# A change to a kernel

A Trainium2 kernel in raw Bass. Each change is traced through the code before it is run; then its result is given, and at the end why.

## The inputs

The reference program's inputs, by name, type and shape:

~~~text
x: float32 [3125, 256]
src: int32 [50000]
dst: int32 [50000]
edge_type_8: int32 [50000]
edge_weight: float32 [50000]
node_type_4: int32 [3125]
L0_gnn_W: float32 [256, 256]
L1_gnn_W1: float32 [256, 256]
L1_gnn_b1: float32 [256]
L1_gnn_W2: float32 [256, 256]
L1_gnn_b2: float32 [256]
L1_gnn_eps: float32 [1]
L1_gnn_offset: float32 [256]
L1_gnn_scale: float32 [256]
L2_gnn_Wq: float32 [256, 256]
L2_gnn_bq: float32 [256]
L2_gnn_Wk: float32 [256, 256]
L2_gnn_bk: float32 [256]
L2_gnn_Wv: float32 [256, 256]
L2_gnn_bv: float32 [256]
L3_gnn_k_linears: float32 [4, 256, 256]
L3_gnn_q_linears: float32 [4, 256, 256]
L3_gnn_v_linears: float32 [4, 256, 256]
L3_gnn_a_linears: float32 [4, 256, 256]
L3_gnn_relation_att: float32 [8, 4, 64, 64]
L3_gnn_relation_msg: float32 [8, 4, 64, 64]
L3_gnn_relation_pri: float32 [8, 4]
L3_gnn_skip: float32 [4]
~~~

## The kernel

This version passes the check below. Parts that the changes do not touch are left out, as marked.

~~~python
import concourse.bass as bass
from concourse import mybir
# ... lines 3 to 8 stand in the diff
AX = mybir.AxisListType
P = 128
D = 256
N_NODES, N_EDGES = 3125, 50000
NT = -(-N_NODES // P)
NP = NT * P
PAD_NODE = NP - 1
GT = 7
HALVES = 2
BODY = GT * HALVES
NB = -(-N_EDGES // (P * BODY))
TILES = NB * BODY
EP = TILES * P
CH = 4
ROWS = TILES // CH
NBR = 2 * TILES
BC = 7
BR = NBR // BC
MERGED = EP
ZERO_ROW = EP + NBR
PROWS = ZERO_ROW + 1
NL = 5
BIG = 1.0e30
RELS, TYPES = 8, 4
assert ROWS * CH == TILES and BR * BC == NBR and NT % NL == 0
class Chain:
    def __init__(self, eng, sem, base=0):
        self.eng, self.sem, self.base, self.n = eng, sem, base, 0
    def __call__(self, ins):
        self.n += 1
        ins.then_inc(self.sem, 1)
        self.eng.wait_ge(self.sem, self.base + self.n)
def wait(eng, sem, value):
    if isinstance(value, int) and value <= 0:
        return
    eng.wait_ge(sem, value)
def hold(eng, seen, sem, value):
    wait(eng, sem, value)
    eng.sem_inc(seen, 1)
# ... lines 48 to 52 left out
class Names:
    def __init__(self, nc, stack):
        self.nc, self.stack = nc, stack
    def sb(self, name, shape, dt=F32):
        return self.stack.enter_context(self.nc.sbuf_tensor(name, shape, dt))
    def ps(self, name, shape, dt=F32):
        return self.stack.enter_context(self.nc.psum_tensor(name, shape, dt))
    def sem(self, name):
        handle = self.nc.alloc_semaphore(name=name)
        self.stack.callback(self.nc.release_semaphore, handle)
        self.stack.callback(self.nc.gpsimd.sem_clear, handle)
        return handle
# ... lines 65 to 68 left out
def mid(ap, count):
    return ap.unsqueeze(1).to_broadcast([ap.shape[0], count, ap.shape[1]])
def constants(nc, k):
    with ExitStack() as st:
        a = Names(nc, st)
        s_fill = a.sem("c_fill")
        with nc.Block() as block:
            @block.gpsimd
            def _(pool):
                done = Chain(pool, s_fill)
                nc.gpsimd.iota(k.iota[:, :], [[1, P]], base=0, channel_multiplier=0,
                               allow_small_or_imprecise_dtypes=True)
                pool.memset(k.ident[:, :], 0.0)
# ... lines 82 to 84 left out
                pool.affine_select(out=k.ident[:, :], in_=k.ident[:, :], compare_op=ALU.not_equal, fill=1.0,
                                   base=0, pattern=[[-1, P]], channel_multiplier=1)
                pool.affine_select(out=k.tri[:, :], in_=k.tri[:, :], compare_op=ALU.is_gt, fill=0.0,
                                   base=0, pattern=[[-1, P]], channel_multiplier=1)
                done(pool.affine_select(out=k.tri_hi[:, :], in_=k.tri_hi[:, :], compare_op=ALU.is_gt, fill=0.0,
                                        base=0, pattern=[[1, NT]], channel_multiplier=-1))
                done(nc.gpsimd.tensor_copy(k.ident_bf[:, :], k.ident[:, :]))
def load_rows(sp, rows, source, sem, pad_tile_free):
    full = N_EDGES // P
    c, r = full // ROWS, full % ROWS
    sp.dma_start(rows[:, 0:c, :], source[0:c * ROWS * P].rearrange("(c t e) -> t c e", t=ROWS, e=P)).then_inc(sem, 16)
    sp.dma_start(rows[0:r, c, :], source[c * ROWS * P:full * P].rearrange("(t e) -> t e", e=P)).then_inc(sem, 16)
    sp.dma_start(rows[r:r + 1, c, 0:N_EDGES - full * P],
                 source[full * P:N_EDGES].rearrange("(t e) -> t e", t=1)).then_inc(sem, 16)
def edge_columns(nc, k, other, key, etype, weight):
    with ExitStack() as st:
# ... lines 101 to 105 left out
        turned = a.ps(k.tag + "ec_turned", [P, 4, CH, P])
        s_pad, s_load, s_row, s_turn, s_col, s_store = (a.sem(k.tag + "ec_" + n) for n in
                                                        ("pad", "load", "row", "turn", "col", "store"))
        with nc.Block() as block:
# ... lines 110 to 126 left out
            def _(dve):
                dve.wait_ge(s_load, 16 * 12)
                nc.vector.tensor_copy(rows_f[:, :, :, :], rows_i[:, :, :, :]).then_inc(s_row, 1)
                dve.wait_ge(s_turn, 1)
                done = Chain(dve, s_col)
                for n in range(4):
                    last = nc.vector.tensor_copy(k.rec[:, :, n].rearrange("p (c t) -> p c t", c=CH), turned[:, n, :, 0:ROWS])
# ... lines 134 to 143 left out
            def _(pe):
                pe.wait_ge(s_row, 1)
                for n in range(4):
                    for c in range(CH):
                        source = rows_w[:, c, :] if n == 3 else rows_f[:, n, c, :]
                        last = nc.tensor.transpose(turned[:, n, c, 0:ROWS], source, k.ident[0:ROWS, 0:ROWS])
                last.then_inc(s_turn, 1)
def degrees(nc, k):
    with ExitStack() as st:
# ... lines 153 to 156 left out
        s_hot, s_used, s_free, s_tot, s_pre, s_v, s_t, s_tt = (a.sem(k.tag + "dg_" + n) for n in
                                                 ("hot", "used", "free", "tot", "pre", "v", "t", "tt"))
        deg = a.sb(k.tag + "dg_deg", [NT, P])
        incl = a.sb(k.tag + "dg_incl", [NT, P])
        before = a.ps(k.tag + "dg_before", [NT, 1])
        ends = a.sb(k.tag + "dg_ends", [NT, 4, P])
        ei = a.sb(k.tag + "dg_ei", [NT, 8, P], I32)
        ef = a.sb(k.tag + "dg_ef", [NT, 8, P])
        turned = a.ps(k.tag + "dg_turned", [P, 2, 32])
        with nc.Block() as block:
            @block.vector
            def _(dve):
                def body(b):
                    for h in range(HALVES):
                        cols = bass.ds(b * BODY + h * GT, GT)
                        wait(dve, s_free, b * 2 + (h - 1))
                        nc.vector.tensor_tensor(hot_hi[:, h, :, :], mid(k.iota[:, 0:NT], GT), bcast(k.hi_col[:, cols], NT), ALU.is_equal)
                        nc.vector.tensor_tensor(hot_lo[:, h, :, :], mid(k.iota[:, :], GT), bcast(k.lo_col[:, cols], P), ALU.is_equal).then_inc(s_hot, 1)
                repeat(dve, NB, body)
                dve.wait_ge(s_used, 1)
                done = Chain(dve, s_v)
                done(nc.vector.tensor_copy(deg[:, :], hist[:, :]))
                done(nc.vector.memset(ef[:, 0, :], 0.0))
                done(nc.vector.tensor_tensor_scan(incl[:, :], ef[:, 0, :], deg[:, :], 0.0, ALU.add, ALU.add))
                dve.sem_inc(s_tot, 1)
                dve.wait_ge(s_pre, 1)
                e0, e1 = ends[:, 0, :], ends[:, 1, :]
                done(nc.vector.tensor_scalar(e1, incl[:, :], before[:, 0:1], None, ALU.add))
                done(nc.vector.tensor_tensor(e0, e1, deg[:, :], ALU.subtract))
                done(nc.vector.tensor_copy(k.first_pos[:, :], e0))
                done(nc.vector.tensor_scalar(ends[:, 2, :], e1, 1.0, 0.0, ALU.subtract, ALU.max))
# ... lines 188 to 192 left out
                done(nc.vector.tensor_scalar(ei[:, 5, :], ei[:, 1, :], P - 1, None, ALU.bitwise_and))
                done(nc.vector.tensor_copy(ef[:, 3:6, :], ei[:, 3:6, :]))
                t0, t1, tail = ef[:, 3, :], ef[:, 4, :], ef[:, 5, :]
                last, same, none, inside, across = (ef[:, n, :] for n in (6, 7, 0, 1, 2))
                done(nc.vector.tensor_scalar(last, tail, 0.0, None, ALU.is_equal))
                done(nc.vector.tensor_tensor(same, t0, t1, ALU.is_equal))
                done(nc.vector.tensor_scalar(inside, t0, float(P), float(P - 1), ALU.mult, ALU.add))
                done(nc.vector.tensor_tensor(inside, inside, e0, ALU.subtract))
                done(nc.vector.tensor_tensor(inside, inside, last, ALU.mult))
                done(nc.vector.tensor_tensor(inside, inside, e0, ALU.add))
                done(nc.vector.tensor_scalar(across, t1, 2.0, float(MERGED), ALU.mult, ALU.add))
                done(nc.vector.tensor_tensor(across, across, last, ALU.add))
                done(nc.vector.tensor_tensor(inside, inside, across, ALU.subtract))
                done(nc.vector.tensor_tensor(inside, inside, same, ALU.mult))
                done(nc.vector.tensor_tensor(inside, inside, across, ALU.add))
                done(nc.vector.tensor_scalar(none, deg[:, :], 0.0, None, ALU.is_equal))
                done(nc.vector.tensor_scalar(across, inside, -1.0, float(ZERO_ROW), ALU.mult, ALU.add))
                done(nc.vector.tensor_tensor(across, across, none, ALU.mult))
                done(nc.vector.tensor_tensor(inside, inside, across, ALU.add))
                dve.sem_inc(s_t, 1)
                dve.wait_ge(s_tt, 1)
                done(nc.vector.tensor_copy(k.sum_row[:, :], turned[:, 0, 0:NT]))
                done(nc.vector.tensor_copy(k.deg[:, :], turned[:, 1, 0:NT]))
            @block.tensor
            def _(pe):
                nc.tensor.matmul(hist[:, :], k.zeros_bf[:, 0:NT], k.zeros_bf[:, :], start=True, stop=False)
                def body(b):
                    for h in range(HALVES):
                        pe.wait_ge(s_hot, b * 2 + (h + 1))
                        for j in range(GT):
                            last = nc.tensor.matmul(hist[:, :], hot_hi[:, h, j, :], hot_lo[:, h, j, :],
                                                    start=False, stop=False)
                        last.then_inc(s_free, 1)
                repeat(pe, NB, body)
                nc.tensor.matmul(hist[:, :], k.zeros_bf[:, 0:NT], k.zeros_bf[:, :], start=False, stop=True).then_inc(s_used, 1)
                pe.wait_ge(s_tot, 1)
                nc.tensor.matmul(before[:, :], k.tri_hi[0:NT, 0:NT], incl[:, P - 1:P], start=True, stop=True).then_inc(s_pre, 1)
                pe.wait_ge(s_t, 1)
                nc.tensor.transpose(turned[:, 0, 0:NT], ef[:, 1, :], k.ident[0:NT, 0:NT])
                nc.tensor.transpose(turned[:, 1, 0:NT], deg[:, :], k.ident[0:NT, 0:NT]).then_inc(s_tt, 1)
def ranks(nc, k):
    with ExitStack() as st:
# ... lines 235 to 242 stand in the diff
        part = a.sb(k.tag + "rk_part", [P, 2, 2 * GT])
        index = a.sb(k.tag + "rk_index", [P, 2, GT], I32)
        rec_ring = a.sb(k.tag + "rk_rec_ring", [P, 2, GT, 4])
        table = a.ps(k.tag + "rk_table", [NT, GT + 1, P])
        picked = [a.ps(k.tag + f"rk_picked{h}", [P, 8, P]) for h in range(2)]
# ... lines 248 to 255 stand in the diff
                def body(b):
                    for h in range(HALVES):
                        wait(sp, s_free, b * 2 + (h - 1))
                        sp.dma_start(key_row[:, h, :], k.key_pad[bass.ds(b * (BODY * P) + h * GT * P, GT * P)]
                                     .partition_broadcast(P)).then_inc(s_row[h], 16)
# ... lines 261 to 275 stand in the diff
                        dve.sem_inc(s_hot, 1)
                        done(nc.vector.tensor_copy(key_ring[:, h, :], k.key_col[:, cols]))
                        dve.wait_ge(s_row[h], b * 16 + 16)
                        for j in range(GT):
                            done(nc.vector.scalar_tensor_tensor(
# ... lines 281 to 286 stand in the diff
                                out=junk[:, j, :], in0=picked[h][:, j, :], scalar=1.0, in1=hot_lo[:, h, j, :],
                                op0=ALU.mult, op1=ALU.mult, accum_out=part[:, h, GT + j:GT + j + 1]))
                        wait(dve, s_scat[h], b * (16 * GT))
                        done(nc.vector.tensor_copy(rec_ring[:, h, :, :], k.rec[:, cols, :]))
                        done(nc.vector.tensor_tensor(index[:, h, :], part[:, h, 0:GT], part[:, h, GT:2 * GT], ALU.add))
                        dve.sem_inc(s_index, 1)
                    assert done.n == PER
                repeat(dve, NB, body)
            @block.scalar
            def _(act):
# ... lines 297 to 303 stand in the diff
            @block.tensor
            def _(pe):
                def body(b):
                    for h in range(HALVES):
                        pe.wait_ge(s_hot, b * 2 + (h + 1))
                        for j in range(GT):
# ... lines 310 to 329 stand in the diff
            def _(pool):
                limit = pool.snap(pool.to_reg(EP - 1))
                def body(b):
                    for h in range(HALVES):
                        pool.wait_ge(s_index, b * 2 + (h + 1))
                        pool.sem_inc(s_seen, 1)
                        for j in range(GT):
                            pool.indirect_dma_start(k.rec_sorted, bass.IndirectOffsetOnAxis(ap=index[:, h, j:j + 1], axis=0),
                                                    rec_ring[:, h, j, :], None, bounds_check=limit, oob_is_err=False).then_inc(s_scat[h], 16)
                repeat(pool, NB, body)
                for h in range(HALVES):
                    pool.wait_ge(s_scat[h], 16 * GT * NB)
def edge_meta(nc, k):
    with ExitStack() as st:
        a = Names(nc, st)
        rows = a.sb(k.tag + "em_rows", [ROWS, CH, P, 4])
        start = a.sb(k.tag + "em_start", [ROWS, CH, P])
        pos = a.sb(k.tag + "em_pos", [ROWS, CH, P])
        slot = a.sb(k.tag + "em_slot", [ROWS, CH, P])
        last = a.sb(k.tag + "em_last", [ROWS, CH, P])
        reset = a.sb(k.tag + "em_reset", [ROWS, 2, CH, P])
        rel = a.sb(k.tag + "em_rel", [ROWS, CH, P])
        ends = a.sb(k.tag + "em_ends", [ROWS, CH, 2])
        zero = a.sb(k.tag + "em_zero", [ROWS, P])
        key = a.sb(k.tag + "em_key", [P, NBR])
        turned = [a.ps(k.tag + f"em_turned{n}", [P, CH, P]) for n in range(6)]
        s_load, s_v, s_rows, s_turn, s_store, s_key = (a.sem(k.tag + "em_" + n) for n in ("load", "v", "rows", "turn", "store", "key"))
        src, dst, typ, wgt = (rows[:, :, :, n] for n in range(4))
        with nc.Block() as block:
            @block.sync
            def _(sp):
# ... lines 361 to 363 left out
                for n in range(2 if k.attention else 0):
                    for heads in (8, 4):
                        for c in range(CH):
                            sp.dma_start(k.resets[n][heads][c * ROWS:(c + 1) * ROWS, :, :], mid(reset[:, n, c, :], heads)).then_inc(s_store, 16)
# ... lines 368 to 371 left out
            def _(dve):
                done = Chain(dve, s_v)
# ... lines 374 to 377 left out
                done(nc.vector.tensor_tensor(last[:, :, :], start[:, :, :], mid(k.iota[0:ROWS, :], CH), ALU.mult))
                for c in range(CH):
                    done(nc.vector.tensor_tensor_scan(pos[:, c, :], zero[:, :], last[:, c, :], 0.0, ALU.add, ALU.max))
                done(nc.vector.tensor_tensor(last[:, :, :], dst, dst[:, :, P - 1:P].to_broadcast([ROWS, CH, P]), ALU.is_equal))
                done(nc.vector.tensor_scalar(slot[:, :, :], pos[:, :, :], -1.0, float(P - 1), ALU.mult, ALU.add))
                done(nc.vector.tensor_tensor(slot[:, :, :], slot[:, :, :], last[:, :, :], ALU.mult))
                done(nc.vector.tensor_tensor(slot[:, :, :], slot[:, :, :], pos[:, :, :], ALU.add))
# ... lines 385 to 390 left out
                done(nc.vector.tensor_tensor(rel[:, :, :], rel[:, :, :], src, ALU.add))
                dve.sem_inc(s_rows, 1)
                dve.wait_ge(s_turn, 1)
                for out, n in ((k.slot, 0), (k.weight, 1), (k.other_idx, 2)) + (((k.start, 3), (k.key_idx, 4), (k.rel_idx, 5)) if k.attention else ()):
                    done(nc.vector.tensor_copy(out[:, :].rearrange("p (c t) -> p c t", c=CH), turned[n][:, :, 0:ROWS]))
# ... lines 396 to 398 left out
                if k.attention:
                    nc.vector.tensor_scalar(k.cut[:, 0, :], k.keep[0:8, :], 1.0, BIG, ALU.subtract, ALU.mult)
                    nc.vector.memset(k.cut[:, 1, NBR - 1:NBR], -BIG)
                    done(nc.vector.tensor_scalar(k.cut[:, 1, 0:NBR - 1], k.keep[0:8, 1:NBR], 1.0, BIG, ALU.subtract, ALU.mult))
            @block.tensor
            def _(pe):
                pe.wait_ge(s_rows, 1)
                for n, q in enumerate((slot[:, :, :], wgt, src, start[:, :, :], dst, rel[:, :, :])):
                    for c in range(CH):
                        ins = nc.tensor.transpose(turned[n][:, c, 0:ROWS], q[:, c, :], k.ident[0:ROWS, 0:ROWS])
                ins.then_inc(s_turn, 1)
class Shared:
    def __init__(self, a):
        self.iota, self.ident, self.tri, self.tri_hi = (
            a.sb(n, [P, w]) for n, w in (("iota", P), ("ident", P), ("tri", P), ("tri_hi", NT)))
# ... lines 414 to 418 left out
        self.iota, self.ident, self.tri, self.tri_hi = k.iota, k.ident, k.tri, k.tri_hi
# ... lines 420 to 440 left out
        o.first_pos = t.sb(tag + "first_pos", [NT, P])
# ... lines 442 to 446 left out
def sum_edges(nc, k, tag, table, partial, weighted):
    with ExitStack() as st:
        a = Names(nc, st)
        got = a.sb(tag + "got", [P, 2, GT, D])
        hot = a.sb(tag + "hot", [P, 2, GT, P])
# ... lines 452 to 455 left out
        s_out = [a.sem(f"{tag}s_out{h}") for h in range(2)]
        s_idx, s_seen, s_hot, s_v, s_acc, s_sums = (a.sem(tag + n) for n in ("s_idx", "s_seen", "s_hot", "s_v", "s_acc", "s_sums"))
        with nc.Block() as block:
# ... lines 459 to 461 left out
                def body(b):
                    for h in range(HALVES):
                        hold(pool, s_seen, s_acc, b * BODY + (h - 1) * GT)
                        nc.gpsimd.tensor_copy(idx[:, h, :], k.other_idx[:, bass.ds(b * BODY + h * GT, GT)]).then_inc(s_idx, 1)
                        hold(pool, s_seen, s_idx, b * 2 + (h + 1))
                        for j in range(GT):
                            pool.indirect_dma_start(got[:, h, j, :], None, table, bass.IndirectOffsetOnAxis(ap=idx[:, h, j:j + 1], axis=0),
                                                    bounds_check=limit, oob_is_err=False).then_inc(s_got[h], 16)
                repeat(pool, NB, body)
            @block.vector
            def _(dve):
                def body(b):
                    for h in range(HALVES):
                        cols = bass.ds(b * BODY + h * GT, GT)
                        wait(dve, s_acc, b * BODY + (h - 1) * GT)
                        ins = nc.vector.tensor_tensor(hot[:, h, :, :], mid(k.iota[:, :], GT), bcast(k.slot[:, cols], P), ALU.is_equal)
                        if weighted:
                            ins.then_inc(s_v, 1)
                            dve.wait_ge(s_v, b * 2 + (h + 1))
                            ins = nc.vector.tensor_tensor(hot[:, h, :, :], hot[:, h, :, :], bcast(k.weight[:, cols], P), ALU.mult)
                        ins.then_inc(s_hot, 1)
                repeat(dve, NB, body)
            @block.tensor
            def _(pe):
                def body(b):
                    for h in range(HALVES):
                        pe.wait_ge(s_hot, b * 2 + (h + 1))
                        pe.wait_ge(s_got[h], b * (16 * GT) + 16 * GT)
                        for j in range(GT):
                            wait(pe, s_sums, b * BODY + ((h - 1) * GT + j + 1))
                            nc.tensor.matmul(acc[j][:, 0:D], hot[:, h, j, :], got[:, h, j, :], start=True, stop=True).then_inc(s_acc, 1)
                repeat(pe, NB, body)
            @block.scalar
            def _(act):
                def body(b):
                    for h in range(HALVES):
                        wait(act, s_out[h], b * 16)
                        for j in range(GT):
                            act.wait_ge(s_acc, b * BODY + (h * GT + j + 1))
                            nc.scalar.copy(sums[:, h, j, :], acc[j][:, 0:D]).then_inc(s_sums, 1)
# ... lines 502 to 504 left out
                def body(b):
                    for h in range(HALVES):
                        sp.wait_ge(s_sums, b * BODY + (h + 1) * GT)
                        sp.dma_start(partial[bass.ds(b * (BODY * P) + h * GT * P, GT * P), :].rearrange("(t s) w -> s t w", s=P),
                                     sums[:, h, :, :]).then_inc(s_out[h], 16)
# ... lines 510 to 512 left out
def attend_edges(nc, k, tag, table, main_idx, limit_rows, own, heads, scale, partial):
# ... lines 514 to 516 left out
    with ExitStack() as st:
# ... lines 518 to 520 left out
        hot = a.sb(tag + "hot", [P, 2, GT, P])
# ... lines 522 to 532 left out
        s_out = [a.sem(f"{tag}s_out{h}") for h in range(2)]
        s_cut = [a.sem(f"{tag}s_cut{h}") for h in range(2)]
        s_idx, s_seen, s_v, s_read, s_score, s_flip, s_segmax, s_back, s_diff, s_exp, s_val, s_acc, s_sums = (
            a.sem(tag + "s_" + n) for n in ("idx", "seen", "v", "read", "score", "flip", "segmax", "back", "diff", "exp",
                                            "val", "acc", "sums"))
        with nc.Block() as block:
# ... lines 539 to 542 left out
                def body(b):
                    for h in range(HALVES):
                        cols = bass.ds(b * BODY + h * GT, GT)
                        hold(pool, s_seen, s_val, b * 2 + (h - 1))
                        nc.gpsimd.tensor_copy(idx[:, h, 0, :], main_idx[:, cols]).then_inc(s_idx, 1)
                        nc.gpsimd.tensor_copy(idx[:, h, 1, :], k.key_idx[:, cols]).then_inc(s_idx, 1)
                        hold(pool, s_seen, s_idx, b * 4 + (2 * h + 2))
                        for j in range(GT):
                            pool.indirect_dma_start(got[:, h, j, :], None, table, bass.IndirectOffsetOnAxis(ap=idx[:, h, 0, j:j + 1], axis=0),
                                                    bounds_check=limit, oob_is_err=False).then_inc(s_got[h], 16)
                            pool.indirect_dma_start(mine[:, h, j, :], None, own, bass.IndirectOffsetOnAxis(ap=idx[:, h, 1, j:j + 1], axis=0),
                                                    bounds_check=own_limit, oob_is_err=False).then_inc(s_got[h], 16)
                repeat(pool, NB, body)
            @block.sync
            def _(sp):
                def body(b):
                    for h in range(HALVES):
                        wait(sp, s_segmax, b * 2 + (h - 1))
                        for n in range(2):
                            sp.dma_start(cuts[:, h, n, :], k.resets[n][heads].rearrange("t h e -> (t h) e")[bass.ds(b * (BODY * heads) + h * GT * heads, HT), :]).then_inc(s_cut[h], 16)
                repeat(sp, NB, body)
            @block.vector
            def _(dve):
                PER = 2 * 8
                def body(b):
                    done = Chain(dve, s_v, b * PER)
                    for h in range(HALVES):
# ... lines 570 to 573 left out
                        dve.sem_inc(s_score, 1)
                        wait(dve, s_acc, b * BODY + (h - 1) * GT)
# ... lines 576 to 580 left out
                        dve.sem_inc(s_segmax, 1)
                        dve.wait_ge(s_back, b * 2 + (h + 1))
                        done(nc.vector.tensor_tensor(diff[:, h, :], score[:, h, :], flip[:, 2 + h, 0:HT], ALU.subtract))
                        dve.sem_inc(s_diff, 1)
# ... lines 585 to 590 left out
                        dve.sem_inc(s_val, 1)
# ... lines 592 to 594 left out
            def _(pe):
                def products(b, h):
                    pe.wait_ge(s_val, b * 2 + (h + 1))
                    for j in range(GT):
                        wait(pe, s_sums, b * BODY + ((h - 1) * GT + j + 1))
                        nc.tensor.matmul(acc[j][:, 0:W], hot[:, h, j, :], val[:, h, j, :], start=True, stop=True).then_inc(s_acc, 1)
                def body(b):
                    for h in range(HALVES):
                        hold(pe, s_read, s_score, b * 2 + (h + 1))
                        nc.tensor.transpose(flip[0:HT, h, :], score[:, h, :], k.ident[:, :]).then_inc(s_flip, 1)
                        hold(pe, s_read, s_segmax, b * 2 + (h + 1))
                        nc.tensor.transpose(flip[:, 2 + h, 0:HT], segmax[:, h, :], k.ident[0:HT, 0:HT]).then_inc(s_back, 1)
                        products(b, h)
                repeat(pe, NB, body)
            @block.scalar
            def _(act):
                def body(b):
                    for h in range(HALVES):
                        act.wait_ge(s_diff, b * 2 + (h + 1))
                        nc.scalar.activation(val[:, h, :, D:D + heads], diff[:, h, :].rearrange("p (t h) -> p t h", h=heads),
                                             ACT.Exp, scale=scale).then_inc(s_exp, 1)
                        wait(act, s_out[h], b * 16)
                        for j in range(GT):
                            act.wait_ge(s_acc, b * BODY + (h * GT + j + 1))
                            nc.scalar.copy(sums[:, h, j, :], acc[j][:, 0:W]).then_inc(s_sums, 1)
                        act.wait_ge(s_sums, b * BODY + (h + 1) * GT)
                        act.dma_start(partial[bass.ds(b * (BODY * P) + h * GT * P, GT * P), :].rearrange("(t s) w -> s t w", s=P),
                                      sums[:, h, :, :]).then_inc(s_out[h], 16)
# ... lines 623 to 625 left out
def merge(nc, k, tag, partial, heads, scale):
    W = D + 2 * heads
    with ExitStack() as st:
# ... lines 629 to 633 left out
        pick = a.sb(tag + "pick", [8, 2, P]) if heads else None
# ... lines 635 to 637 left out
        turn = [a.ps(f"{tag}turn{n}", [P, 2, 512]) for n in range(4 if heads else 2)]
        s_load, s_zero, s_turn, s_cols, s_v, s_f, s_scaled, s_total, s_back, s_rows, s_store, s_pick, s_exp, s_fac = (
            a.sem(tag + n) for n in ("load", "zero", "turn", "cols", "v", "f", "scaled", "total", "back", "rows", "store", "pick", "exp", "fac"))
        def parts(n):
            return ((0, 0, SPLIT[0] * BR), (1, SPLIT[0] * BR, NBR))
        with nc.Block() as block:
# ... lines 644 to 666 left out
            def _(pe):
# ... lines 668 to 672 left out
                ins.then_inc(s_turn, 1)
                if heads:
                    pe.wait_ge(s_pick, 3)
# ... lines 676 to 695 left out
            def _(dve):
                done = Chain(dve, s_v)
                dve.wait_ge(s_turn, 1)
# ... lines 699 to 701 left out
                if heads:
# ... lines 703 to 706 left out
                    dve.sem_inc(s_cols, 1)
# ... lines 708 to 712 left out
                    dve.sem_inc(s_f, 1)
# ... lines 714 to 722 left out
                dve.sem_inc(s_total, 1)
# ... lines 724 to 734 left out
                dve.sem_inc(s_rows, 1)
# ... lines 736 to 747 left out
def linear(nc, k, tag, source, chunks, weights, width, dest=None, relu=False, bias=None, types=1, stores=()):
    KC = chunks * types
    banks = -(-width // 512)
    with ExitStack() as st:
        a = Names(nc, st)
        turned = a.sb(tag + "turned", [P, 2, KC, P])
# ... lines 754 to 757 left out
        s_mask, s_flip, s_turned, s_acc, s_out, s_seen = (a.sem(tag + n) for n in ("mask", "flip", "turned", "acc", "out", "seen"))
        s_store = [a.sem(f"{tag}store{n}") for n in range(2)]
# ... lines 760 to 764 left out
        with nc.Block() as block:
            @block.tensor
            def _(pe):
                def body(b):
                    for j in range(NL):
# ... lines 770 to 774 left out
                        for q in range(KC):
                            last = nc.tensor.transpose(flip[n][:, q * P:(q + 1) * P],
                                                       masked[:, n, q // chunks, (q % chunks) * P:(q % chunks + 1) * P], k.ident[:, :])
                        last.then_inc(s_flip, 1)
                        pe.wait_ge(s_turned, b * NL + (j + 1))
                        wait(pe, s_out, b * NL + (j + 1 - before(j)))
                        for lo, hi in spans:
                            for q in range(KC):
                                last = nc.tensor.matmul(acc[n][:, lo:hi], turned[:, n, q, :], weights[:, q, lo:hi],
                                                        start=(q == 0), stop=(q == KC - 1 and bias is None))
                            if bias is not None:
                                last = nc.tensor.matmul(acc[n][:, lo:hi], k.ones[:, :], bias[:, lo:hi], start=False, stop=True)
                        last.then_inc(s_acc, 1)
                repeat(pe, NT // NL, body)
            @block.vector
            def _(dve):
                def body(b):
                    for j in range(NL):
                        c = b * NL + j
                        wait(dve, s_flip, b * NL + (j + 1 - before(j)))
                        if types > 1:
                            ins = nc.vector.tensor_tensor(masked[:, buf(j), :, :],
                                                          source[:, bass.ds(c, 1), :].to_broadcast([P, types, chunks * P]),
                                                          bcast(k.mask[:, bass.ds(c * types, types)], chunks * P), ALU.mult)
                        else:
                            ins = nc.vector.tensor_copy(masked[:, buf(j), :, :], source[:, bass.ds(c, 1), :])
                        ins.then_inc(s_mask, 1)
                repeat(dve, NT // NL, body)
            @block.scalar
            def _(act):
                def body(b):
                    for j in range(NL):
                        n = buf(j)
                        c = b * NL + j
                        act.wait_ge(s_flip, b * NL + (j + 1))
                        wait(act, s_acc, b * NL + (j + 1 - before(j)))
                        nc.scalar.copy(turned[:, n, :, :].rearrange("p q w -> p (q w)"), flip[n][:, 0:KC * P]).then_inc(s_turned, 1)
                        act.wait_ge(s_acc, b * NL + (j + 1))
                        if dest is None:
                            used = 3 if n == 0 else 2
                            wait(act, s_store[n], (b * used + j // 2) * (16 * len(stores)))
                            out = ring[:, n, :]
                        else:
                            out = dest[:, bass.ds(c, 1), 0:width].rearrange("p o w -> p (o w)")
                        nc.scalar.activation(out, acc[n][:, 0:width], ACT.Relu if relu else ACT.Copy).then_inc(s_out, 1)
                repeat(act, NT // NL, body)
            @block.sync
            def _(sp):
                def body(b):
                    for j in range(NL):
                        if stores:
                            sp.wait_ge(s_out, b * NL + (j + 1))
                        for table, col, lo, w in stores:
                            if dest is None:
                                data = ring[:, buf(j), lo:lo + w]
                            else:
                                data = dest[:, bass.ds(b * NL + j, 1), lo:lo + w].rearrange("p o w -> p (o w)")
                            sp.dma_start(table[bass.ds(b * (NL * P) + j * P, P), col:col + w], data).then_inc(s_store[buf(j)], 16)
# ... lines 833 to 836 left out
def normalise(nc, k, tag, y, tmp, eps, scale=None, offset=None, add=None):
    with ExitStack() as st:
        a = Names(nc, st)
        mean, var = a.sb(tag + "mean", [P, NT]), a.sb(tag + "var", [P, NT])
        s_v, s_var, s_std = (a.sem(tag + n) for n in ("v", "sv", "std"))
        with nc.Block() as block:
            @block.vector
            def _(dve):
# ... lines 845 to 851 left out
                dve.sem_inc(s_var, 1)
# ... lines 853 to 864 left out
def vector_steps(nc, k, tag, steps):
    with ExitStack() as st:
        a = Names(nc, st)
        s_v = a.sem(tag + "v")
# ... lines 869 to 874 left out
def zero_fill(nc, k, tag, *tensors):
    with ExitStack() as st:
        s_fill = Names(nc, st).sem(tag + "fill")
# ... lines 878 to 882 left out
def copies(nc, k, tag, moves):
    with ExitStack() as st:
        a = Names(nc, st)
        s_dma = a.sem(tag + "dma")
# ... lines 887 to 892 left out
def relate(nc, k, tag, kv, weights, table):
    with ExitStack() as st:
        a = Names(nc, st)
        rows = a.sb(tag + "rows", [P, 2, 2 * D])
        turned = a.sb(tag + "turned", [P, 2, 4 * P])
# ... lines 898 to 900 left out
        s_load = [a.sem(f"{tag}load{n}") for n in range(2)]
        s_store = [a.dma_sem(f"{tag}store{n}") for n in range(2)]
        s_flip, s_turned, s_seen, s_seen2 = (a.sem(tag + n) for n in ("s_flip", "s_turned", "seen", "seen2"))
        s_acc = [a.sem(f"{tag}acc_s{n}") for n in range(2)]
        s_out = [a.sem(f"{tag}out{n}") for n in range(2)]
        def before(j):
            return 1 if j == 0 else 2
        def copied(eng, copy, b, side):
            for j in range(NL):
                n = j % 2
                used = 3 if n == 0 else 2
                wait(eng, s_store[n], (b * used + j // 2) * 16)
                for q in (side, side + 2):
                    eng.wait_ge(s_acc[side], b * (2 * NL) + (2 * j + q // 2 + 1))
                    copy(ring[:, n, :, q * P:(q + 1) * P], acc[side][:, :].rearrange("p (r w) -> p r w", w=P)).then_inc(s_out[side], 1)
        with nc.Block() as block:
            @block.sync
            def _(sp):
                def body(b):
                    for j in range(NL):
                        wait(sp, s_flip, b * NL + (j + 1 - before(j)))
                        sp.dma_start(rows[:, j % 2, :], kv[bass.ds(b * (NL * P) + j * P, P), :]).then_inc(s_load[j % 2], 16)
# ... lines 923 to 925 left out
                def body(b):
                    for j in range(NL):
                        for side in range(2):
                            hold(pool, s_seen, s_out[side], b * (2 * NL) + 2 * (j + 1))
                        pool.dma_start(table.rearrange("(r n) w -> n r w", r=RELS)[bass.ds(b * (NL * P) + j * P, P), :, :],
                                       ring[:, j % 2, :, :]).then_inc(s_store[j % 2], 16)
# ... lines 932 to 935 left out
            def _(pe):
                def body(b):
                    for j in range(NL):
                        n = j % 2
                        used = 3 if n == 0 else 2
                        wait(pe, s_turned, b * NL + (j + 1 - before(j)))
                        hold(pe, s_seen2, s_load[n], (b * used + j // 2) * 16 + 16)
                        for q in range(4):
                            last = nc.tensor.transpose(flip[n][:, q * P:(q + 1) * P], rows[:, n, q * P:(q + 1) * P], k.ident[:, :])
                        last.then_inc(s_flip, 1)
                        pe.wait_ge(s_turned, b * NL + (j + 1))
                        for q in range(4):
                            wait(pe, s_out[q % 2], b * (2 * NL) + (2 * j + q // 2))
                            for lo in range(0, RELS * P, 512):
                                last = nc.tensor.matmul(acc[q % 2][:, lo:lo + 512], turned[:, n, q * P:(q + 1) * P],
                                                        weights[:, q, lo:lo + 512], start=True, stop=True)
                            last.then_inc(s_acc[q % 2], 1)
                repeat(pe, NT // NL, body)
            @block.scalar
            def _(act):
                def body(b):
                    for j in range(NL):
                        act.wait_ge(s_flip, b * NL + (j + 1))
                        wait(act, s_acc[1], b * (2 * NL) + 2 * (j + 1 - before(j)))
                        nc.scalar.copy(turned[:, j % 2, :], flip[j % 2][:, :]).then_inc(s_turned, 1)
                        n = j % 2
                        wait(act, s_store[n], (b * (3 if n == 0 else 2) + j // 2) * 16)
                        for q in (0, 2):
                            act.wait_ge(s_acc[0], b * (2 * NL) + (2 * j + q // 2 + 1))
                            nc.scalar.copy(ring[:, n, :, q * P:(q + 1) * P], acc[0][:, :].rearrange("p (r w) -> p r w", w=P)).then_inc(s_out[0], 1)
# ... lines 966 to 969 left out
def relation_weights(nc, k, a, ins, out):
    dk = D // 4
    with ExitStack() as st:
# ... lines 973 to 976 left out
        s_zero, s_load, s_flip, s_v = (t.sem("rw_" + n) for n in ("zero", "load", "flip", "v"))
        with nc.Block() as block:
# ... lines 979 to 983 left out
            def _(sp):
                sp.wait_ge(s_zero, 2)
                for kc in range(2):
                    for h2 in range(2):
                        lo, hi = h2 * dk, (h2 + 1) * dk
                        sp.dma_start(att[lo:hi, kc, :, lo:hi], ins["relation_att"][:, 2 * kc + h2].rearrange("r d e -> d r e")).then_inc(s_load, 16)
# ... lines 990 to 996 left out
            def _(pe):
                pe.wait_ge(s_load, 16 * 12)
                for kc in range(2):
                    for r in range(RELS):
                        last = nc.tensor.transpose(flip[:, kc * RELS + r, :], att[:, kc, r, :], k.ident[:, :])
                last.then_inc(s_flip, 1)
# ... lines 1003 to 1010 left out
def node_constants(nc, k, ins):
    with ExitStack() as st:
# ... lines 1013 to 1020 left out
        s_pad, s_load, s_v, s_row, s_kind, s_deg, s_root, s_exp = (a.sem("nc_" + n) for n in ("pad", "load", "v", "row", "skind", "deg", "sroot", "exp"))
        full = N_NODES // P
        with nc.Block() as block:
# ... lines 1024 to 1034 left out
            def _(pe):
                pe.wait_ge(s_row, 1)
                nc.tensor.transpose(kind[:, 0:NT], rows_f[:, :], k.ident[0:NT, 0:NT]).then_inc(s_kind, 1)
# ... lines 1038 to 1044 left out
            def _(dve):
# ... lines 1046 to 1049 left out
                dve.sem_inc(s_row, 1)
                done(nc.vector.tensor_scalar(some[:, :], k.deg[:, :], 1.0, None, ALU.max))
                dve.sem_inc(s_deg, 1)
# ... lines 1053 to 1075 left out
def program(nc, ins, out):
    WMAX = D + 16
    full = N_NODES // P
    with ExitStack() as st:
# ... lines 1080 to 1086 left out
        X, H, S = (b[:, :, 0:D] for b in bufs)
        def table(name, rows, width):
# ... lines 1089 to 1131 left out
        X, H, S = (b[:, :, 0:D] for b in bufs)
# ... lines 1133 to 1202 left out
~~~

## The check

Each version is built for the chip and then run in the instruction-level simulator with its race detector on. The run must end, and the outputs must be finite and agree with the reference within bounds. A version can fail by a data race, a semaphore race, a deadlock, NaN or inf, wrong values, a read of memory that it has not written, or a refusal by the build. The simulator fills memory that was never written with NaN and refuses most reads of bytes that still belong to an earlier tile.

## Change 1, to the kernel above

~~~diff
--- before.py
+++ after.py
@@ -3,6 +3,7 @@
 from contextlib import ExitStack
 F32 = mybir.dt.float32
 BF16 = mybir.dt.bfloat16
+F16 = mybir.dt.float16
 I32 = mybir.dt.int32
 ALU = mybir.AluOpType
 ACT = mybir.ActivationFunctionType
@@ -235,8 +236,11 @@
         a = Names(nc, st)
         hot_hi = a.sb(k.tag + "rk_hot_hi", [P, 2, GT, NT], BF16)
         hot_lo = a.sb(k.tag + "rk_hot_lo", [P, 2, GT, P], BF16)
-        hot_hi_t = a.sb(k.tag + "rk_hot_hi_t", [NT, 2, GT, P])
-        snap = a.sb(k.tag + "rk_snap", [NT, 2, GT + 1, P])
+        hot_hi_t = a.sb(k.tag + "rk_hot_hi_t", [NT, 2, GT, P], F16)
+        snap = a.sb(k.tag + "rk_snap", [NT, 2, GT, P], F16)
+        base = a.sb(k.tag + "rk_base", [NT, P])
+        base_i = a.sb(k.tag + "rk_base_i", [NT, 2, P], I32)
+        parts = a.sb(k.tag + "rk_parts", [NT, 2, 2, P], F16)
         key_row = a.sb(k.tag + "rk_key_row", [P, 2, GT * P])
         key_ring = a.sb(k.tag + "rk_key_ring", [P, 2, GT])
         junk = a.sb(k.tag + "rk_junk", [P, GT, P])
@@ -248,8 +252,8 @@
         turned = [a.ps(k.tag + f"rk_turned{h}", [NT, 8, P], BF16) for h in range(2)]
         s_row = [a.sem(k.tag + f"rk_row{h}") for h in range(2)]
         s_scat = [a.dma_sem(k.tag + f"rk_scat{h}") for h in range(2)]
-        s_hot, s_turn, s_turned, s_snap, s_table, s_pick, s_index, s_v, s_seen, s_free, s_taken = (
-            a.sem(k.tag + "rk_" + n) for n in ("hot", "turn", "turned", "snap", "stable", "pick", "index", "v", "seen", "free", "taken"))
+        s_hot, s_turn, s_turned, s_snap, s_table, s_pick, s_index, s_v, s_seen, s_free, s_taken, s_base = (
+            a.sem(k.tag + "rk_" + n) for n in ("hot", "turn", "turned", "snap", "stable", "pick", "index", "v", "seen", "free", "taken", "sbase"))
         with nc.Block() as block:
             @block.sync
             def _(sp):
@@ -261,15 +265,24 @@
                 repeat(sp, NB, body)
             @block.vector
             def _(dve):
-                PER = 2 * (4 + 2 * GT)
+                PER = 2 * (9 + 2 * GT)
                 def one_hots(h, tile):
                     cols = bass.ds(tile, GT)
                     nc.vector.tensor_tensor(hot_hi[:, h, :, :], mid(k.iota[:, 0:NT], GT), bcast(k.hi_col[:, cols], NT), ALU.is_equal)
                     return nc.vector.tensor_tensor(hot_lo[:, h, :, :], mid(k.iota[:, :], GT), bcast(k.lo_col[:, cols], P), ALU.is_equal)
-                Chain(dve, s_v)(one_hots(0, 0))
+                def split_base(done, h):
+                    done(nc.vector.tensor_copy(base_i[:, 0, :], base[:, :]))
+                    done(nc.vector.tensor_scalar(base_i[:, 1, :], base_i[:, 0, :], 255, None, ALU.bitwise_and))
+                    done(nc.vector.tensor_copy(parts[:, h, 0, :], base_i[:, 1, :]))
+                    done(nc.vector.tensor_tensor(parts[:, h, 1, :], base[:, :], base_i[:, 1, :], ALU.subtract))
+                    dve.sem_inc(s_base, 1)
+                start = Chain(dve, s_v)
+                start(one_hots(0, 0))
                 dve.sem_inc(s_hot, 1)
-                def body(b):
-                    done = Chain(dve, s_v, b * PER + 1)
+                start(nc.vector.tensor_copy(base[:, :], k.first_pos[:, :]))
+                split_base(start, 0)
+                def body(b):
+                    done = Chain(dve, s_v, b * PER + start.n)
                     for h in range(HALVES):
                         cols = bass.ds(b * BODY + h * GT, GT)
                         done(one_hots((h + 1) % 2, b * BODY + (h + 1) * GT))
@@ -281,6 +294,9 @@
                                 out=junk[:, j, :], in0=key_row[:, h, j * P:(j + 1) * P], scalar=key_ring[:, h, j:j + 1],
                                 in1=k.tri[:, :], op0=ALU.is_equal, op1=ALU.mult, accum_out=part[:, h, j:j + 1]))
                         dve.sem_inc(s_free, 1)
+                        dve.wait_ge(s_snap, b * 2 + (h + 1))
+                        done(nc.vector.tensor_tensor(base[:, :], base[:, :], snap[:, h, GT - 1, :], ALU.add))
+                        split_base(done, (h + 1) % 2)
                         dve.wait_ge(s_pick, b * 2 + (h + 1))
                         for j in range(GT):
                             done(nc.vector.scalar_tensor_tensor(
@@ -297,7 +313,7 @@
                 def body(b):
                     for h in range(HALVES):
                         act.wait_ge(s_table, b * 2 + (h + 1))
-                        nc.scalar.copy(snap[:, h, :, :], table[:, :, :]).then_inc(s_snap, 1)
+                        nc.scalar.copy(snap[:, h, :, :], table[:, 0:GT, :]).then_inc(s_snap, 1)
                         act.wait_ge(s_turn, b * 2 + (h + 1))
                         nc.scalar.copy(hot_hi_t[:, h, :, :], turned[h][:, 0:GT, :]).then_inc(s_turned, 1)
                 repeat(act, NB, body)
@@ -310,20 +326,20 @@
                             last = nc.tensor.transpose(turned[h][:, j, :], hot_hi[:, h, j, :], k.ident_bf[:, :])
                         last.then_inc(s_turn, 1)
                         hold(pe, s_taken, s_snap, b * 2 + h)
-                        first = isinstance(b, int) and h == 0
-                        base = k.first_pos[:, :] if first else snap[:, (h + 1) % 2, GT, :]
-                        for lo, hi in ((0, 4), (4, GT + 1)):
-                            nc.tensor.matmul(table[:, lo:hi, :], k.ident[0:NT, 0:NT], mid(base, hi - lo), start=True, stop=True)
-                            for j in range(min(hi - 1, GT)):
-                                lo_j = max(lo, j + 1)
+                        for lo, hi in ((0, 4), (4, GT)):
+                            for j in range(hi):
+                                lo_j = max(lo, j)
                                 last = nc.tensor.matmul(table[:, lo_j:hi, :], hot_hi[:, h, j, :], mid(hot_lo[:, h, j, :], hi - lo_j),
-                                                        start=False, stop=True, skip_group_check=True)
+                                                        start=(j == 0), stop=True, skip_group_check=(j > 0))
                         last.then_inc(s_table, 1)
-                        pe.wait_ge(s_turned, b * 2 + (h + 1))
-                        pe.wait_ge(s_snap, b * 2 + (h + 1))
-                        wait(pe, s_index, b * 2 + (h - 1))
+                        hold(pe, s_taken, s_turned, b * 2 + (h + 1))
+                        hold(pe, s_taken, s_snap, b * 2 + (h + 1))
+                        hold(pe, s_taken, s_base, b * 2 + (h + 1))
+                        hold(pe, s_taken, s_index, b * 2 + (h - 1))
                         for j in range(GT):
-                            last = nc.tensor.matmul(picked[h][:, j, :], hot_hi_t[:, h, j, :], snap[:, h, j, :], start=True, stop=True)
+                            terms = [parts[:, h, 0, :], parts[:, h, 1, :]] + ([snap[:, h, j - 1, :]] if j else [])
+                            for n, term in enumerate(terms):
+                                last = nc.tensor.matmul(picked[h][:, j, :], hot_hi_t[:, h, j, :], term, start=(n == 0), stop=(n == len(terms) - 1))
                         last.then_inc(s_pick, 1)
                 repeat(pe, NB, body)
             @block.gpsimd
~~~

### Trace

1. The hunks, in order.
   - A name `F16` is added.
   - In `ranks`, `hot_hi_t` and `snap` become F16, and `snap` shrinks from GT+1 to GT columns. New SBUF: `base` [25,128] fp32, `base_i` [25,2,128] I32, `parts` [25,2,2,128] F16.
   - A semaphore `s_base` is added.
   - DVE: `PER` is changed, `split_base` is added, and the prologue loads and splits `base`. Each half waits on `s_snap`, adds `snap[:, h, GT-1]` to `base` and splits again.
   - ACT copies only `table[:, 0:GT, :]`.
   - PE: `table` holds counts only. Waits become `hold`s on `s_taken`, and `picked` sums two or three terms.

2. Constants. NT=25, NB=ceil(50000/1792)=28, EP=50176, so there are 56 halves; g=2b+h below. SBUF bytes per partition: `hot_hi_t` 7168 to 3584, `snap` 8192 to 3584, new 512+1024+1024=2560. The net is -5632, so space closes. PSUM tensors are unchanged.

3. Does the DVE chain count agree? Per half: one_hots 1, key_ring 1, first loop 7, base add 1, split 4, second loop 7, rec_ring 1, index 1, which is 23. `PER = 2 * (9 + 2 * GT)` = 46 agrees with `assert done.n == PER`. The prologue makes 1+1+4=6 calls, and the body base is `b * PER + start.n` = 6, 52, ..., 27*46+6=1248. `start` is not called afterwards, so 6 stays fixed.

4. Is the `table` arithmetic right? Span (0,4): j=0 writes columns 0:4 with start, j=1 adds to 1:4, j=2 to 2:4, j=3 to 3:4. Span (4,7): j=0 writes 4:7 with start, j=1..4 add to 4:7, j=5 to 5:7, j=6 to 6:7. Column j holds the inclusive count of tiles 0..j. The spans are 4*512=2048 bytes and 1536 bytes, in different banks, so the second start does not clear the first span's bits. The Trainium skill's PSUM page says that start clears bits over the whole 2 KiB bank for the quadrants written. Column 7 is now unwritten, and ACT reads only 0:7. That closes.

5. Does `picked` suffer from that same clearing? Four j share one bank, each 512 bytes. For j=1: `parts[h,0]` with start, `parts[h,1]` accumulates, `snap[j-1]` accumulates and stops. The start of j=2 clears bits only after group j=1 has ended, and the data remain. No two groups are open together.

6. Are the numbers exact in fp16? A `snap` cell is at most 7*128=896, below 2048, so exact. `base` is at most 50176. The low part is `& 255`, at most 255. The high part is a multiple of 256 up to 196*256=50176, below fp16's 65504 and needing 8 significant bits. One-hot entries are 0 or 1, and PSUM adds in fp32. The fp32-to-int32 copy takes whole numbers, and `bitwise_and` is int32 in and out, like `ei`. The subtraction has fp32 and int32 inputs, and DVE converts each input stream, exactly below 2^24. Both matmul operands are F16. Nothing is rounded.

7. Is the meaning kept? Formerly column j was first position + earlier halves + tiles 0..j-1. Now it is low + high + `snap[j-1]`, with no third term at j=0. `base` for g=0 is `first_pos`. After half g, `snap[:, h, 6]`, the whole half's count, is added and the split goes to slot (h+1)%2 for g+1. The values match.

8. Who writes before the first read? `base` is copied in the prologue. `base_i[0]`, `base_i[1]`, then `parts[0,0]` and `parts[0,1]` follow, each with the chain wait. `parts[1]` is written in half 0 and first read by PE at g=1. `s_base` is 1 after the prologue and g+2 after DVE half g. PE waits for g+1: 1, 2, a middle half g=27 waits 28 (DVE half 26), the last waits 56 (DVE half 54). The written slot matches the read slot every time.

9. Can DVE overwrite `parts[(h+1)%2]` while PE still reads it for g-1? In half g-1 DVE passed `dve.wait_ge(s_pick, ...)` at value g, raised by the last `picked` matmul of g-1. Matmuls complete in program order by the Trainium skill's TensorE page. The wait orders the overwrite.

10. Can ACT overwrite `snap[h]` at g+2 while DVE still reads `snap[:, h, GT-1]` of g? ACT waits on `s_table` g+3. PE reaches that only past `s_hot` g+3, which DVE raises in half g+1, after the chained base add of half g. PE's own reads at g precede its table matmuls of g+2. That closes by the s_hot to s_table path.

11. Does `table` have a free slot? PE holds on `s_snap` >= g before writing for half g; ACT raised that after reading g-1. At g=0 the value is 0 and no wait is needed. The former first matmul is removed, but the hold still stands before the new first one. `picked[h]` still waits for `s_index` g-1, meaning DVE half g-2 is finished; the values -1 and 0 at g=0,1 skip the wait.

12. Are the fp16 weights loaded too early? `hot_hi_t` was fp32 and loaded by the matmul itself; now a separate LDWEIGHTS may be pulled ahead. The diff turns the waits on `s_turned`, `s_snap`, `s_base` and `s_index` into `hold`s, each a wait followed by a PE semaphore increment, before the first such load. `s_taken` is raised by PE only and awaited nowhere. The ACT rewrite of `hot_hi_t[h]` at g+2 follows `s_turn` g+3, behind the PE reads of g.

13. Is there a cycle? DVE half g waits for `s_snap` g+1, which needs PE table g. That needs `s_hot` g+1 (DVE half g-1) and `s_snap` g. DVE then waits for `s_pick` g+1, needing `s_base` g+1 (half g-1), `s_turned` g+1 and `s_index` g-1. All are earlier or independent, so even half 0 proceeds: the prologue gives `s_hot`=1 and `s_base`=1. No wait points forward.

14. Semaphore ownership: `s_snap` is raised by ACT alone, `s_base` by DVE alone, both monotone, with clears outside the Block. The new DVE inputs all start at partition 0, so no quadrant mismatch arises. The names `rk_parts` and `rk_part` differ, as do `rk_base` and `rk_sbase`.

15. Weighing: no fault was met. The riskiest new access is DVE's read of `snap[:, h, GT - 1, :]` beside ACT's later rewrite, ordered by `s_hot` and then `act.wait_ge(s_table, ...)`. The remaining doubt is a builder rule on the fp32/int32 subtraction into F16. The forecast is that the version passes.

Verdict before the run: it passes the check (chance of passing: 88 in 100).

### Result

The version passed the check.

## Why change 1 passed

A near version failed with a data race:

~~~text
PsumBankConflict: PSUM bank conflict (core 0): DVE READ(into_rk_table) and the earlier Activation READ(into_rk_table) both use PSUM bank 1, partitions 0-31, and nothing orders them: the earlier instruction is Activation instruction #1 and engine DVE is only synchronized with Activation instructions through #0.
Prior Instruction I-766 : ACT TensorCopy wait:S[into_rk_stable]>=1 out=[dt.float16@into_rk_snap_set:[[1792, 25], [1, 896]]] in=[dt.float32@into_rk_table_set:[[1024, 25], [1, 896]]]  update:S[into_rk_snap]++1
[cut]
~~~

From that version to this one:

~~~diff
--- before.py
+++ after.py
@@ -295,6 +295,6 @@
                                 in1=k.tri[:, :], op0=ALU.is_equal, op1=ALU.mult, accum_out=part[:, h, j:j + 1]))
                         dve.sem_inc(s_free, 1)
-                        dve.wait_ge(s_table, b * 2 + (h + 1))
-                        done(nc.vector.tensor_tensor(base[:, :], base[:, :], table[:, GT - 1, :], ALU.add))
+                        dve.wait_ge(s_snap, b * 2 + (h + 1))
+                        done(nc.vector.tensor_tensor(base[:, :], base[:, :], snap[:, h, GT - 1, :], ALU.add))
                         split_base(done, (h + 1) % 2)
                         dve.wait_ge(s_pick, b * 2 + (h + 1))
@@ -327,5 +327,4 @@
                         last.then_inc(s_turn, 1)
                         hold(pe, s_taken, s_snap, b * 2 + h)
-                        hold(pe, s_taken, s_base, b * 2 + (h + 1))
                         for lo, hi in ((0, 4), (4, GT)):
                             for j in range(hi):
@@ -336,4 +335,5 @@
                         hold(pe, s_taken, s_turned, b * 2 + (h + 1))
                         hold(pe, s_taken, s_snap, b * 2 + (h + 1))
+                        hold(pe, s_taken, s_base, b * 2 + (h + 1))
                         hold(pe, s_taken, s_index, b * 2 + (h - 1))
                         for j in range(GT):
~~~

The easiest place to break is the new running sum on DVE. Each half needs the whole half's count, which PE leaves in `table`, while ACT is copying `table[:, 0:GT, :]` into `snap`.

The near version added `table[:, GT - 1, :]` directly, after `dve.wait_ge(s_table, ...)`. ACT's copy starts from the same `s_table`, so nothing ordered the two reads. The message names the pair: the DVE read and Activation instruction #1 (I-766) both use PSUM bank 1, partitions 0-31, and DVE was synchronized only through #0. Column 6 lies in `table`'s second bank. The PSUM skill page gives the deciding rule: two engines may not be on one bank and quadrant at once, read against read included.

Here `dve.wait_ge(s_snap, b * 2 + (h + 1))` follows ACT's finished copy, and the operand is `snap[:, h, GT - 1, :]` in SBUF. DVE no longer touches `table`.

With ACT as its only reader, `hold(pe, s_taken, s_snap, b * 2 + h)` suffices before PE rewrites `table`. The hold on `s_base` can therefore stand later, before the `picked` matmuls that read `parts`.

ACT's rewrite of `snap[h]` two halves on is ordered too: its `s_table` value needs PE past an `s_hot` that DVE raises only after the chained base add.

On a chip. No chip run of this version is shown, and a pass in the simulator leaves that open.

The trace in hindsight. The forecast was right. Step 10 decided it, with step 13: DVE waits for `s_snap` g+1, and the later rewrite of `snap[h]` waits for `s_table` g+3, behind `s_hot` g+3 from half g+1. Step 11 orders `table`'s reuse.

Step 12 is false in "The diff turns the waits on `s_turned`, `s_snap`, `s_base` and `s_index` into `hold`s". Only three waits existed there; the one on `s_base` is new.

The other counts hold: 23 chained calls a half, `PER` 46, start 6, last base 1248, space -5632 bytes. Step 11 treats the first trips as plain integers, which rests on the unprinted `repeat`.

The result settles step 15's doubt: the builder accepts the fp32/int32 subtraction into F16.

To carry over. When a second engine needs a value from a PSUM tensor that another engine is already copying out, check whether both reads hang on the same producer semaphore. Even two reads of one bank and quadrant need an order, which reading the SBUF copy behind the copier's semaphore gives.
